# A change to a kernel

A Trainium2 kernel in raw Bass. Each change is traced through the code before it is run; then its result is given, and at the end why.

## The inputs

From the reference program:

~~~python
kernel_name = 'mk_early_fusion_d1_tok_img1024_r4_8daf4b'
~~~

The reference program's inputs, by name, type and shape:

~~~text
x: float32 [32, 3, 96, 96]
txt: float32 [32, 32, 256]
L0_tok_ln1_g: float32 [768]
L0_tok_ln1_b: float32 [768]
L0_tok_W_proj: float32 [768, 256]
L0_tok_b_proj: float32 [256]
L0_tok_ln2_g: float32 [256]
L0_tok_ln2_b: float32 [256]
L0_tok_cls_token: float32 [1, 1, 256]
L0_tok_pos_emb: float32 [1, 37, 256]
L0_attn_q_w: float32 [16, 64, 256]
L0_attn_q_b: float32 [16, 1, 64]
L0_attn_k_w: float32 [16, 64, 256]
L0_attn_k_b: float32 [16, 1, 64]
L0_attn_v_w: float32 [16, 64, 256]
L0_attn_v_b: float32 [16, 1, 64]
L0_attn_l_w: float32 [256, 1024]
L0_attn_l_b: float32 [1, 256]
L0_ffn_w_g: float32 [256, 8]
L0_ffn_c_fc: float32 [8, 256, 1024]
L0_ffn_c_proj: float32 [8, 1024, 256]
~~~

## The kernel

This version passes the check below. Parts that the changes do not touch are left out, as marked.

~~~python
from contextlib import ExitStack
import concourse.bass as bass
from concourse import mybir
F32 = mybir.dt.float32
F32R = mybir.dt.float32r
BF16 = mybir.dt.bfloat16
I32 = mybir.dt.int32
U32 = mybir.dt.uint32
ALU = mybir.AluOpType
ACT = mybir.ActivationFunctionType
AX = mybir.AxisListType.X
BATCH, SEQ, D = 32, 69, 256
NPATCH, NTXT, PD = 36, 32, 768
HEADS, HD = 16, 64
NEXP, FF, TOPK = 8, 1024, 2
TOKENS = BATCH * SEQ
CAP = TOPK * 5 * TOKENS // (4 * NEXP)
CAP += CAP % 2
# ... lines 19 to 22 left out
KF = FF // 128
PAIRS = HEADS // 2
PT = BATCH * NPATCH // 128
PIECE = 3 * HEADS * HD // 6
A_LN = 3
PBUF = 5
WARM = 4
NOW = 3
BPG = 4
GROUPS = BATCH // BPG
GT = BPG * SEQ
TPG = 3
TR = GT // TPG
TILES = GROUPS * TPG
NQKV = 3 * PAIRS
UNITS = 2 * BPG
BANKS = 4
EARLY = 4
LEAD = 2
RING = 4
EACH = 2 * BPG
# ... lines 44 to 51 stand in the diff
SPOTS = NEXP * PARTS * XT
PICKS = 11
PLACED = 4
SPREAD = 4
FOUND = 4
FAR = 1 << 15
def runs(first, count):
    found = []
    for b in range(BPG):
        n = 0
        while n < count:
            t, r = divmod(b * SEQ + first + n, TR)
            m = min(count - n, TR - r)
            found.append((b, n, r, t, m))
            n += m
    return found
def patch_runs(p):
    found = []
    for n in range(p * 128, (p + 1) * 128):
        b, r = divmod(n, NPATCH)
        t, row = divmod(b * SEQ + 1 + r, TR)
# ... lines 73 to 98 left out
def wait(eng, sem, step, f):
    assert step.k is None or f(step.i) >= 0
    if step.k is not None or f(step.i) > 0:
        eng.wait_ge(sem, step.of(f))
def wait_apart(eng, sem, step, f):
    wait(eng, sem, step, f)
    if step.k is not None:
        eng.nop(nofuse=True)
def bank_uses():
# ... lines 108 to 113 left out
    return {use: (n % BANKS, n // BANKS + 1) for n, use in enumerate(order)}
# ... lines 115 to 137 left out
def program(nc, patches, txt, ln1_g, ln1_b, w_proj, b_proj, ln2_g, ln2_b, cls, pos,
# ... lines 139 to 142 left out
    with ctx:
        def sb(name, shape, dt=F32, stack=ctx):
            return stack.enter_context(nc.sbuf_tensor(name, shape, dt))
        def sem(name):
            return ctx.enter_context(nc.semaphore(name))
# ... lines 148 to 155 left out
        xg = [held[0:XR, i * XT * ROW:(i + 1) * XT * ROW].rearrange("p (t n) -> p t n", n=ROW) for i in range(2)]
# ... lines 157 to 160 left out
        ones = sb("ones", [TR, XR], BF16)
# ... lines 162 to 167 left out
        spot = sb("spot", [TR, XR])
        place_of = sb("place_of", [XR, NEXP, XT])
# ... lines 170 to 180 left out
        part = sb("part", [TR, TOPK, TPG, NEXP])
# ... lines 182 to 184 left out
        carry = sb("carry", [XR, CHOICES])
# ... lines 186 to 189 left out
        in_row = sb("in_row", [TR, TPG * TOPK, XR], BF16)
        in_tile = sb("in_tile", [TR, TPG * TOPK, XT])
        tile_id = sb("tile_id", [TR, TPG * TOPK, PARTS, XT])
        in_spot = sb("in_spot", [TR, TPG * TOPK, NEXP, PARTS * XT], BF16)
        table = sb("table", [XR, TOPK * NEXP, PARTS, XT])
        token = sb("token", [XR, TOPK * NEXP, XT])
        second = sb("second", [XR, NEXP, XT])
        found = sb("found", [XR, NEXP, XT])
        found_ix = [sb(f"found_ix{i}", [XR, XT], I32) for i in range(2)]
        bmem = ctx.enter_context(ExitStack())
        wq_hi = sb("wq_hi", [128, KD, NQKV * 128], F32R, bmem)
        wq_lo = sb("wq_lo", [128, KD, NQKV * 128], F32R, bmem)
        wl_hi = sb("wl_hi", [128, PAIRS, D], F32R, bmem)
        wl_lo = sb("wl_lo", [128, PAIRS, D], F32R, bmem)
        qkv = [sb(f"qkv{i}", [128, 3, GT], F32, bmem) for i in range(RING)]
        with ExitStack() as rmem:
            raw0 = sb("raw0", [128, PAIRS * D + KP * D + 3 * PD], F32, rmem)
# ... lines 207 to 213 stand in the diff
        bq_sb = sb("bq_sb", [128, NQKV], F32, bmem)
        bl_sb = sb("bl_sb", [128, KD], F32, bmem)
        wg_sb = sb("wg_sb", [128, KD, NEXP], F32, bmem)
        wg_mid = sb("wg_mid", [128, KD, NEXP], F32, bmem)
        part_of = sb("part_of", [128, 128], F32, bmem)
        z_stat = sb("z_stat", [128, 6], F32, bmem)
        z_mv = [sb(f"z_mv{i}", [128, 2], F32, bmem) for i in range(2)]
        z_rs = [sb(f"z_rs{i}", [128, 1], F32, bmem) for i in range(2)]
        z_row = [sb(f"z_row{i}", [128, D], F32, bmem) for i in range(4)]
        g2_sb = sb("g2_sb", [128, D], F32, bmem)
        b2_sb = sb("b2_sb", [128, D], F32, bmem)
        bp_sb = sb("bp_sb", [2, D], F32, bmem)
        with ExitStack() as amem:
            pT_hi0 = sb("pT_hi0", [128, KP, 128], F32R, amem)
            pT_lo0 = sb("pT_lo0", [128, KP, 128], F32R, amem)
            a_stat = sb("a_stat", [128, 2, 6], F32, amem)
            a_mv = [sb(f"a_mv{i}", [128, 2], F32, amem) for i in range(4)]
            a_var = [sb(f"a_var{i}", [128, 1], F32, amem) for i in range(4)]
            stat_row = [sb(f"stat_row{i}", [2, 128], F32, amem) for i in range(2)]
            gain_bias = sb("gain_bias", [128, KP, 2], F32, amem)
            sums = sb("sums", [2, D], F32, amem)
            g1_sb = sb("g1_sb", [128, KP], F32, amem)
            b1_sb = sb("b1_sb", [128, KP], F32, amem)
            pT_hi = [pT_hi0, sb("pT_hi1", [128, KP, 128], F32R, amem)]
            pT_lo = [pT_lo0, sb("pT_lo1", [128, KP, 128], F32R, amem)]
            spin = sb("spin", [128, D], BF16, amem)
        flat0 = raw0[:, :]
        wq_raw = raw1[:, :].rearrange("p (k n) -> p k n", k=KD)
        wl_raw = flat0[:, 0:PAIRS * D].rearrange("p (k n) -> p k n", k=PAIRS)
        at = PAIRS * D
        wp_raw = flat0[:, at:at + KP * D].rearrange("p (k n) -> p k n", k=KP)
        at += KP * D
        patch = [flat0[:, at + i * PD:at + (i + 1) * PD] for i in range(3)] + [qkv[2 + i][:, :, :].rearrange("p c n -> p (c n)")[:, 0:PD] for i in range(2)]
        at += 2 * PD
        wp_hi = ctx0[0][:, :, :].rearrange("p c n -> p (c n)")[:, 0:KP * D].rearrange("p (k n) -> p k n", k=KP)
        wp_lo = ctx0[1][:, :, :].rearrange("p c n -> p (c n)")[:, 0:KP * D].rearrange("p (k n) -> p k n", k=KP)
# ... lines 250 to 261 stand in the diff
            xn = sb("xn", [TR, TPG, D], F32, smem)
            n_stat = sb("n_stat", [TR, TPG, 6], F32, smem)
            n_mv = sb("n_mv", [TR, TPG, 2], F32, smem)
            n_rs = sb("n_rs", [TR, TPG], F32, smem)
        bmem.close()
        with ExitStack() as cmem:
            raw_fc = sb("raw_fc", [128, KD, FF], F32, cmem)
            raw_pj = sb("raw_pj", [128, KF, D], F32, cmem)
            fc_hi = sb("fc_hi", [128, KD, FF], F32R, cmem)
            fc_lo = sb("fc_lo", [128, KD, FF], F32R, cmem)
            pj_hi = sb("pj_hi", [128, KF, D], F32R, cmem)
            pj_lo = sb("pj_lo", [128, KF, D], F32R, cmem)
            xe_hi = sb("xe_hi", [128, KD, CAP], F32R, cmem)
            xe_lo = sb("xe_lo", [128, KD, CAP], F32R, cmem)
# ... lines 276 to 282 stand in the diff
        s_wql = [sem(f"s_wql{i}") for i in range(6)]
        s_patch = [sem(f"s_patch{i}") for i in range(PBUF)]
        s_rows = [sem(f"s_rows{i}") for i in range(4)]
        s_spin, s_zeros, s_half, s_masks, s_n_rs, s_m_rs = (
            sem(n) for n in ("s_spin", "s_zeros", "s_half", "s_masks", "s_n_rs", "s_m_rs"))
        s_a_ln, s_a_std, s_z_rs, s_turned, s_stat, s_pT, s_pT_hi, s_pT_lo, s_z, s_z1, s_z_ln, s_zmul, s_zrow = (
            sem(n) for n in ("s_a_ln", "s_a_std", "s_z_rs", "s_turned", "s_stat", "s_pT", "s_pT_hi", "s_pT_lo", "s_z", "s_z1", "s_z_ln",
                             "s_zmul", "s_zrow"))
        s_wp_hi, s_wp_lo, s_wq_hi, s_wq_lo, s_wq_lo2, s_wl_hi, s_wl_lo, s_gb, s_cs, s_sums = (
            sem(n) for n in ("s_wp_hi", "s_wp_lo", "s_wq_hi", "s_wq_lo", "s_wq_lo2", "s_wl_hi", "s_wl_lo", "s_gb", "s_cs", "s_sums"))
        s_full = [sem(f"s_full{i}") for i in range(BANKS)]
        s_free = [sem(f"s_free{i}") for i in range(BANKS)]
        s_h, s_n_ln, s_xn, s_xT_hi, s_xT_lo = (sem(n) for n in ("s_h", "s_n_ln", "s_xn", "s_xT_hi", "s_xT_lo"))
        s_vt, s_score, s_top, s_sub, s_exp, s_zs, s_zi, s_val, s_ctx, s_c_hi, s_c_lo = (
            sem(n) for n in ("s_vt", "s_score", "s_top", "s_sub", "s_exp", "s_zs", "s_zi", "s_val", "s_ctx", "s_c_hi", "s_c_lo"))
        s_begun = sem("s_begun")
        s_h2, s_h2_out, s_m_ln, s_x2 = (sem(n) for n in ("s_h2", "s_h2_out", "s_m_ln", "s_x2"))
        s_pick, s_place, s_found, s_found_ix, s_chosen, s_rank, s_gap, s_egap, s_prob, s_ids, s_sent = (
            sem(n) for n in ("s_pick", "s_place", "s_found", "s_found_ix", "s_chosen", "s_rank", "s_gap", "s_egap",
                             "s_prob", "s_ids", "s_sent"))
        s_reach, s_in_row, s_spread, s_blank, s_parts = (
            sem(n) for n in ("s_reach", "s_in_row", "s_spread", "s_blank", "s_parts"))
        s_half_mid, s_half_gelu, s_half_hi, s_half_lo = (sem(n) for n in ("s_half_mid", "s_half_gelu", "s_half_hi", "s_half_lo"))
        s_part_of, s_wg_mid, s_last, s_denom, s_share = (sem(n) for n in ("s_part_of", "s_wg_mid", "s_last", "s_denom", "s_share"))
# ... lines 307 to 314 stand in the diff
            return bank, lambda i: USE[(kind, i + shift, c)][1]
        def f32(ap):
            return ap.bitcast(F32)
        every = rows[:, :, :].rearrange("p (g t) d -> p t g d", t=TPG)
        block = ctx.enter_context(nc.Block())
        @block.sync
        def _(sp):
            def load_patch(i):
                sp.dma_start(patch[i], patches[i]).then_inc(s_patch[i], 16)
            def load_wq(n):
                w = slice(n * PIECE, (n + 1) * PIECE)
                sp.dma_start(wq_raw[:, :, w], w_qkv.rearrange("(k p) n -> p k n", p=128)[:, :, w]).then_inc(s_wql[n], 16)
            def move_rows(i):
                sp.wait_ge(s_zrow, i + 1)
                for n, m, t, r in PATCH_RUNS[i]:
                    sp.dma_start(rows[r:r + m, t, :], z_row[i % 4][n:n + m, :]).then_inc(s_rows[i % 4], 16)
            sp.dma_start(ident[:, :], ident_in).then_inc(s_ident, 16)
            load_patch(0)
# ... lines 333 to 336 left out
            sp.wait_ge(s_zeros, 1)
# ... lines 338 to 346 left out
            for b in range(BPG):
                t, r = divmod(b * SEQ, TR)
# ... lines 349 to 404 left out
            sp.wait_ge(s_added, 16 * XT * NEXP)
        @block.gpsimd
        def _(pool):
# ... lines 408 to 412 left out
            pool.memset(pos_sb[:, :, :], 0.0).then_inc(s_zeros, 1)
# ... lines 414 to 419 left out
            pool.iota(carry[:, :], pattern=[[CAP - 1, TOPK], [0, NEXP]], base=0, channel_multiplier=0,
# ... lines 421 to 425 left out
            pool.iota(place_of[:, :, :], pattern=[[0, NEXP], [XR, XT]], base=0, channel_multiplier=1,
                      allow_small_or_imprecise_dtypes=True).then_inc(s_masks, 1)
            pool.iota(begins[:, :], pattern=[[XR, XT + 1]], base=0, channel_multiplier=0,
                      allow_small_or_imprecise_dtypes=True).then_inc(s_masks, 1)
            pool.iota(spot[:, :], pattern=[[1, XR]], base=-XR, channel_multiplier=0,
# ... lines 431 to 434 left out
            pool.memset(begins[:, XT:XT + 1], float(CAP)).then_inc(s_masks, 1)
# ... lines 436 to 439 left out
            def add_positions(st, shift):
                g = st.of(lambda i: i + shift)
                r = rows[:, g * TPG:(g + 1) * TPG, 0:D] if st.k is None else rows[:, bass.ds(g * TPG, TPG), 0:D]
                pool.tensor_tensor(r, r, pos_sb[:, :, :], ALU.add).then_inc(s_h, 1)
# ... lines 444 to 449 left out
            def shift_rows(i):
                z = z_row[i % 4][:, :]
                pool.wait_ge(s_zmul, i + 1)
                pool.tensor_tensor(z, z, b2_sb[:, :], ALU.add).then_inc(s_zrow, 1)
# ... lines 454 to 492 left out
            def root_mid(st, shift):
                if st.i + shift >= 1:
                    wait_apart(pool, s_sent, st, lambda i: 16 * (i + shift))
                root(m_rs[:, :], st, s_m_ln, lambda i: 3 * (i + shift + 1), s_m_rs)
# ... lines 497 to 499 left out
            def weigh(st, shift):
# ... lines 501 to 509 left out
                pool.tensor_tensor(prob[:, 1, :], prob[:, 0, :], e_gap[:, :], ALU.mult).then_inc(s_prob, 1)
                before(3)
                for k in range(TOPK):
                    pool.tensor_tensor(part[:, k, :, :], chosen[:, :, k, :],
                                       prob[:, k, :].unsqueeze(2).broadcast_to([TR, TPG, NEXP]), ALU.mult).then_inc(s_prob, 1)
                before(5)
                pool.tensor_tensor(sent[:, :, D + 1:], part[:, 0, :, :], part[:, 1, :, :], ALU.add).then_inc(s_prob, 1)
# ... lines 517 to 522 left out
            def spread(st, shift):
# ... lines 524 to 531 left out
                for n in range(PARTS):
                    pool.tensor_tensor(tile_id[:, :, n, :].rearrange("p (t k) s -> p t k s", k=TOPK),
                                       in_tile[:, :, :].rearrange("p (t k) s -> p t k s", k=TOPK),
                                       parts_of[:, t, n:n + 1].unsqueeze(3).broadcast_to([TR, TPG, TOPK, XT]), ALU.mult)\
# ... lines 536 to 540 left out
                pool.tensor_tensor(in_spot[:, :, :, :],
# ... lines 542 to 544 left out
                                   .broadcast_to([TR, TPG * TOPK, NEXP, PARTS * XT]), ALU.mult).then_inc(s_spread, 1)
            def weigh_last():
# ... lines 547 to 551 left out
                pool.tensor_tensor(gap[:, :], gap[:, :], m_rs[:, :], ALU.mult).then_inc(s_gap, 1)
# ... lines 553 to 555 left out
                pool.tensor_tensor(prob[:, 1, :], prob[:, 0, :], e_gap[:, :], ALU.mult).then_inc(s_share, 1)
                pool.wait_ge(s_share, 2)
                for k in range(TOPK):
                    pool.tensor_tensor(part[:, k, :, :], chosen[:, :, k, :],
                                       prob[:, k, :].unsqueeze(2).broadcast_to([TR, TPG, NEXP]), ALU.mult).then_inc(s_prob, 1)
                before(2)
                pool.tensor_tensor(sent[:, :, D + 1:], part[:, 0, :, :], part[:, 1, :, :], ALU.add).then_inc(s_prob, 1)
# ... lines 563 to 583 left out
            for i in range(2):
                pool.memset(xg[i][:, :, :], 0.0).then_inc(s_zeros, 1)
            pool.wait_ge(s_zeros, 3)
            pool.memset(xg[0][:, :, D:D + 1].bitcast(I32), FAR).then_inc(s_blank, 1)
            root_mid(Step(GROUPS), -1)
            weigh_last()
            spread(Step(GROUPS), -1)
            def fetch(st, shift):
                p = (st.i + shift) % 2
                if st.k is not None or st.i + shift > 0:
                    pool.memset(xg[p][:, :, D:D + 1].bitcast(I32), FAR).then_inc(s_blank, 1)
                wait(pool, s_blank, st, lambda i: i + shift + 1)
                wait_apart(pool, s_found_ix, st, lambda i: i + shift + 1)
                for t, n in enumerate(SIZES):
                    pool.indirect_dma_start(xg[p][0:n, t, :], None, x2_dram,
                                            bass.IndirectOffsetOnAxis(ap=found_ix[p][0:n, t:t + 1].bitcast(U32), axis=0),
                                            bounds_check=TOKENS - 1, oob_is_err=False).then_inc(s_xg[p][t * 2 // XT], 16)
                    if t == 0 and st.k is None and st.i + shift == 0:
                        pool.sem_inc(s_begun, 1)
# ... lines 603 to 608 stand in the diff
                if st.i == 0:
                    pool.wait_ge(s_h2_out, 16 * GROUPS)
                if st.i + 1 < NEXP:
                    fetch(st, 1)
                for t, n in enumerate(SIZES):
                    wait_apart(pool, s_yrow, st, lambda i: XT * i + t + 1)
                    pool.indirect_dma_start(out, bass.IndirectOffsetOnAxis(ap=xg[p][0:n, t, D:D + 1].bitcast(U32), axis=0),
                                            yrow[p][0:n, t, :], None, bounds_check=TOKENS - 1, oob_is_err=False,
                                            compute_op=ALU.add).then_inc(s_added, 16)
            sweep(pool, stage_d, NEXP, 1, 1, 2)
        @block.scalar
        def _(act):
            def high_patches(i):
                act.wait_ge(s_pT, i + 1)
                if i >= 2:
                    act.wait_ge(s_z, i - 1)
                for h in range(2):
                    act.activation(pT_hi[i % 2][:, 3 * h:3 * h + 3, :],
                                   pair[i % 2][:, h, 0:384].rearrange("p (k n) -> p k n", k=3), ACT.Copy).then_inc(s_pT_hi, 1)
            def put_stats(i):
# ... lines 629 to 631 left out
                act.activation(stat_row[i % 2][:, :], vt_ps[0:2, 0:128], ACT.Copy).then_inc(s_stat, 1)
            def scale_rows(i):
# ... lines 634 to 636 left out
                act.activation(z, z, ACT.Copy, scale=z_rs[i % 2][:, 0:1]).then_inc(s_zmul, 1)
# ... lines 638 to 641 left out
            def high_wq(n):
                w = slice(n * PIECE, (n + 1) * PIECE)
                act.wait_ge(s_wql[n], 16)
                act.activation(wq_hi[:, :, w], wq_raw[:, :, w], ACT.Copy).then_inc(s_wq_hi, 1)
# ... lines 646 to 651 left out
            def put_xT(st, shift, blocks=range(KD)):
                for c in blocks:
                    bank, nth = use("xt", st, shift, c)
                    wait(act, s_full[bank], st, nth)
                    act.activation(xT_hi[(st.i + shift) % 2][:, c, :], shared[bank][:, 0:GT], ACT.Copy).then_inc(s_xT_hi, 1)
# ... lines 657 to 661 left out
            def put_ctx(st, u):
                wait(act, s_ctx, st, lambda i: UNITS * i + u + 1)
                act.activation(ctx_hi[st.i % 2][:, u, :], ct_ps[:, 0:GT], ACT.Copy).then_inc(s_c_hi, 1)
# ... lines 665 to 673 left out
            def put_x2T(st, shift):
                for c in range(KD):
                    bank, nth = use("x2t", st, shift, c)
                    wait(act, s_full[bank], st, nth)
                    act.activation(x2T[:, c, :], shared[bank][:, 0:GT], ACT.Copy).then_inc(s_free[bank], 1)
# ... lines 679 to 681 left out
            for k in range(KP):
                act.activation(wp_hi[:, k, :], wp_raw[:, k, :], ACT.Copy, scale=g1_sb[:, k:k + 1]).then_inc(s_wp_hi, 1)
            for i in range(PT):
# ... lines 685 to 703 left out
                if i >= PT - 2:
                    act.wait_ge(s_wll, 16)
                    w = slice((i - PT + 2) * 4, (i - PT + 3) * 4)
                    act.activation(wl_hi[:, w, :], wl_raw[:, w, :], ACT.Copy).then_inc(s_wl_hi, 1)
# ... lines 708 to 714 left out
            def take_rows():
                act.wait_ge(s_m_ln, 3 * (GROUPS - 1) + 1)
                for n, (a, b) in enumerate(((0, 1), (1, TPG))):
                    bank, nth = USE[("ytr", GROUPS - 1, n)]
                    copied = act.activation(h2[:, a:b, :], shared[bank][0:TR, 0:(b - a) * D].rearrange("p (t d) -> p t d", d=D),
                                            ACT.Copy).then_inc(s_free[bank], 1)
# ... lines 721 to 750 left out
            def split_fc(st, shift, q):
                wait(act, s_fcl, st, lambda i: 16 * (i + shift + 1))
                wait(act, s_mid, st, lambda i: KF * (i + shift))
                w = slice(q * FF // 4, (q + 1) * FF // 4)
                act.activation(fc_hi[:, :, w], raw_fc[:, :, w], ACT.Copy).then_inc(s_fc_hi, 1)
            def split_pj(st, q):
                wait(act, s_pjl, st, lambda i: 16 * (i + 1))
                wait(act, s_y, st, lambda i: XT * i)
                w = slice(q * KF // 4, (q + 1) * KF // 4)
                act.activation(pj_hi[:, w, :], raw_pj[:, w, :], ACT.Copy).then_inc(s_pj_hi, 1)
            def put_xe(st, shift):
                for n in range(2 * KD):
                    c, h = n // 2, n % 2
                    wait(act, s_xe, st, lambda i: 2 * KD * (i + shift) + n + 1)
                    bank = (vt_ps, ct_ps)[h]
                    a, b = HALVES[h]
                    act.activation(xe_hi[:, c, a:b], bank[:, 0:b - a], ACT.Copy).then_inc(s_xe_hi, 1)
            for q in range(4):
                split_fc(Step(0), 0, q)
            def put_first(h):
                a, b = HALVES[h]
                for c in range(KD):
                    act.wait_ge(s_xe, KD * h + c + 1)
                    act.activation(xe_hi[:, c, a:b], (vt_ps, ct_ps)[c][:, 0:b - a], ACT.Copy).then_inc(s_xe_hi, 1)
# ... lines 775 to 777 left out
                if f >= 2:
                    act.wait_ge(s_half_lo, f - 1)
                act.activation(act_f[f % 2][:, a:b], pair[f % 2][:, 0, 0:b - a], ACT.Gelu).then_inc(s_half_gelu, 1)
            put_first(0)
            for f in range(EARLY):
                first_gelu(f)
            put_first(1)
            for f in range(EARLY, KF):
                first_gelu(f)
            def stage_d(st):
                first = st.i == 0 and st.k is None
                for f in range(KF):
                    wait(act, s_mid, st, lambda i: KF * i + f + 1)
                    wait(act, s_act_lo, st, lambda i: KF * i + f - 1)
                    if first and f < 2:
                        act.wait_ge(s_half_lo, KF - 1 + f)
                    for h, (a, b) in list(enumerate(HALVES))[first:]:
                        gelu = act.activation(act_f[f % 2][:, a:b], pair[f % 2][:, h, 0:b - a], ACT.Gelu)
# ... lines 796 to 805 stand in the diff
            def norm_patches(i):
                dve.wait_ge(s_patch[i % PBUF], 16 * (i // PBUF + 1))
                x = patch[i % PBUF]
                for h in range(2):
                    stats = dve.bn_stats(a_stat[:, h, :], x[:, h * 384:(h + 1) * 384])
                stats.then_inc(s_a_ln, 1)
                if i >= 4:
                    dve.wait_ge(s_turned, i - 3)
                dve.wait_ge(s_a_ln, A_LN * i + 1)
                dve.bn_aggr(a_mv[i % 4][:, :], a_stat[:, :, :].rearrange("p a b -> p (a b)")).then_inc(s_a_ln, 1)
                dve.wait_ge(s_a_ln, A_LN * i + 2)
                dve.tensor_scalar(a_var[i % 4][:, :], a_mv[i % 4][:, 1:2], EPS, None, ALU.add).then_inc(s_a_ln, 1)
            def low_patches(i):
                for h in range(2):
                    dve.wait_ge(s_pT_hi, 2 * i + h + 1)
                    dve.tensor_tensor(pT_lo[i % 2][:, 3 * h:3 * h + 3, :],
                                      pair[i % 2][:, h, 0:384].rearrange("p (k n) -> p k n", k=3),
                                      f32(pT_hi[i % 2][:, 3 * h:3 * h + 3, :]), ALU.subtract).then_inc(s_pT_lo, 1)
            def norm_z(i):
# ... lines 825 to 834 left out
                dve.scalar_tensor_tensor(z_rs[p][:, :], a_var[i % 4][:, :], EPS, z_mv[p][:, 1:2], ALU.mult, ALU.add).then_inc(s_z_ln, 1)
# ... lines 836 to 838 left out
                dve.scalar_tensor_tensor(z, raw, z_mv[p][:, 0:1], g2_sb[:, :], ALU.subtract, ALU.mult).then_inc(s_z1, 1)
# ... lines 840 to 844 left out
            def norm_in(st, shift):
                src = rows_of(st, shift)
                wait(dve, s_h, st, lambda i: i + shift + 1)
                for t in range(TPG):
                    stats = dve.bn_stats(n_stat[:, t, :], src[t])
# ... lines 850 to 855 left out
                dve.tensor_scalar(n_rs[:, :], n_mv[:, :, 1], EPS, None, ALU.add).then_inc(s_n_ln, 1)
# ... lines 857 to 860 left out
            def norm_in_end(st, shift):
                src = rows_of(st, shift)
                wait(dve, s_n_rs, st, lambda i: i + shift + 1)
                for t in range(TPG):
                    done = dve.tensor_scalar(xn[:, t, :], src[t], n_mv[:, t, 0:1], n_rs[:, t:t + 1],
                                             ALU.subtract, ALU.mult)
# ... lines 867 to 876 left out
            def take_max(st, u):
                sc = pair[0][0:SEQ, :, 0:GT].rearrange("s e (q k) -> s e q k", k=SEQ)
                tp = top[:, :].rearrange("s (e q) -> s e q", e=2)
# ... lines 880 to 884 left out
                dve.tensor_tensor(ex, sc, tp.unsqueeze(3).broadcast_to([SEQ, 2, BPG, SEQ]), ALU.subtract)\
                    .then_inc(s_sub, 1)
            def sum_exp(st, u):
                wait(dve, s_exp, st, lambda i: UNITS * i + u + 1)
                dve.tensor_reduce(zsum[:, :], expo[u % 2][:, :, :], AX, ALU.add).then_inc(s_zs, 1)
                wait(dve, s_zs, st, lambda i: UNITS * i + u + 1)
                dve.reciprocal(zinv[:, :], zsum[:, :]).then_inc(s_zi, 1)
            def weigh_values(st, u):
# ... lines 893 to 895 left out
                zi = zinv[:, :].rearrange("s (e q) -> s q e", e=2).unsqueeze(3).broadcast_to([SEQ, BPG, 2, HD])
                dve.tensor_tensor(vals[u % 2][:, :, :].rearrange("s (q e) d -> s q e d", e=2),
                                  vt_ps[0:SEQ, :].rearrange("s (q e d) -> s q e d", e=2, d=HD), zi, ALU.mult)\
# ... lines 899 to 908 left out
            def norm_last():
                last = GROUPS - 1
                for n, tiles in enumerate((range(1), range(1, TPG))):
                    bank, nth = USE[("ytr", last, n)]
                    dve.wait_ge(s_full[bank], nth)
                    for t in tiles:
                        at = (t - tiles[0]) * D
                        stats = dve.bn_stats(m_stat[:, t, :], shared[bank][0:TR, at:at + D])
                stats.then_inc(s_m_ln, 1)
                dve.wait_ge(s_m_ln, 3 * last + 1)
                for t in range(TPG):
                    stats = dve.bn_aggr(m_mv[:, t, :], m_stat[:, t, :])
                stats.then_inc(s_m_ln, 1)
                dve.wait_ge(s_m_ln, 3 * last + 2)
                dve.tensor_scalar(m_rs[:, :], m_mv[:, :, 1], EPS, None, ALU.add).then_inc(s_m_ln, 1)
# ... lines 924 to 926 left out
            def residual(st, shift):
                g = st.of(lambda i: i + shift)
                parts = ((0, 1), (1, TPG))
                for n, (a, b) in enumerate(parts):
                    bank, nth = use("ytr", st, shift, n)
                    wait(dve, s_full[bank], st, nth)
                    src = rows[:, g * TPG + a:g * TPG + b, 0:D] if st.k is None else rows[:, bass.ds(g * TPG + a, b - a), 0:D]
                    dve.tensor_tensor(h2[:, a:b, :], shared[bank][0:TR, 0:(b - a) * D].rearrange("p (t d) -> p t d", d=D),
                                      src, ALU.add).then_inc(s_free[bank], 1)
            def norm_mid(st, shift):
# ... lines 937 to 940 left out
                for t in range(TPG):
                    stats = dve.bn_stats(m_stat[:, t, :], h2[:, t, :])
                stats.then_inc(s_m_ln, 1)
                wait_apart(dve, s_m_ln, st, lambda i: 3 * (i + shift) + 1)
                for t in range(TPG):
                    stats = dve.bn_aggr(m_mv[:, t, :], m_stat[:, t, :])
                stats.then_inc(s_m_ln, 1)
                wait(dve, s_m_ln, st, lambda i: 3 * (i + shift) + 2)
                dve.tensor_scalar(m_rs[:, :], m_mv[:, :, 1], EPS, None, ALU.add).then_inc(s_m_ln, 1)
            def norm_mid_end(st, shift):
                wait(dve, s_m_rs, st, lambda i: i + shift + 1)
                wait(dve, s_h2, st, lambda i: i + shift + 1)
                for t in range(TPG):
                    done = dve.tensor_scalar(sent[:, t, 0:D], h2[:, t, :], m_mv[:, t, 0:1], m_rs[:, t:t + 1],
                                             ALU.subtract, ALU.mult)
# ... lines 956 to 963 left out
            def pick(st, shift, k):
                at = 6 * k
                src = (logits, rest)[k][:, :, :]
# ... lines 967 to 978 left out
                dve.tensor_reduce(best[:, k, :], src, AX, ALU.max).then_inc(s_pick, 1)
                before(at + 1)
                dve.tensor_tensor(is_top[:, :, :], src, wide(best[:, k, :]), ALU.is_equal).then_inc(s_pick, 1)
                before(at + 2)
                dve.scalar_tensor_tensor(cand[:, :, :], is_top[:, :, :], -float(NEXP), expert[:, :, :], ALU.mult, ALU.add)\
# ... lines 984 to 987 left out
                dve.scalar_tensor_tensor(chosen[:, :, k, :], expert[:, :, :], -float(NEXP), wide(first[:, k, :]),
                                         ALU.add, ALU.is_equal).then_inc(s_pick, 1)
                before(at + 5)
                if k == 0:
                    dve.scalar_tensor_tensor(rest[:, :, :], chosen[:, :, 0, :], -3.0e38, logits[:, :, :], ALU.mult, ALU.add)\
                        .then_inc(s_pick, 1)
                else:
                    dve.tensor_tensor(chosen_b[:, :, :], chosen[:, :, :, :].rearrange("p t k e -> p t (k e)"),
                                      sign[:, :, :].rearrange("p k e -> p (k e)").unsqueeze(1)
                                      .broadcast_to([TR, TPG, CHOICES]), ALU.mult).then_inc(s_chosen, 1)
            def take_counts(st, shift):
                bank, nth = use("rank", st, shift, 0)
                wait(dve, s_full[bank], st, nth)
                dve.tensor_tensor(rank[:, :, :], shared[bank][0:TR, 0:TPG * CHOICES].rearrange("p (t c) -> p t c", c=CHOICES),
                                  carry[0:TR, :].unsqueeze(1).broadcast_to([TR, TPG, CHOICES]), ALU.add).then_inc(s_rank, 1)
                wait(dve, s_rank, st, lambda i: i + shift + 1)
                dve.tensor_tensor(carry[:, :], carry[:, :], shared[bank][0:XR, TPG * CHOICES:(TPG + 1) * CHOICES], ALU.add)\
                    .then_inc(s_free[bank], 1)
            def put_place(st, shift):
# ... lines 1007 to 1010 left out
                dve.tensor_tensor(rank[:, :, :], rank[:, :, :], chosen[:, :, :, :].rearrange("p t k e -> p t (k e)"), ALU.mult)\
                    .then_inc(s_place, 1)
                before(1)
                dve.tensor_reduce(place[:, :], rank[:, :, :].rearrange("p t (k e) -> p (t k) e", e=NEXP), AX, ALU.add)\
# ... lines 1015 to 1019 left out
            def put_row(st, shift):
# ... lines 1021 to 1024 left out
                dve.tensor_reduce(tile_no[:, :], reached[:, :, 0:XT], AX, ALU.add).then_inc(s_place, 1)
                before(3)
                dve.scalar_tensor_tensor(row_no[:, :], tile_no[:, :], -float(XR), place[:, :], ALU.mult, ALU.add)\
                    .then_inc(s_place, 1)
                before(4)
                dve.tensor_tensor(in_row[:, :, :], row_no[:, :].unsqueeze(2).broadcast_to([TR, TPG * TOPK, XR]),
                                  spot[:, :].unsqueeze(1).broadcast_to([TR, TPG * TOPK, XR]), ALU.is_equal).then_inc(s_in_row, 1)
                wait(dve, s_free[bank], st, nth)
            def add_table(st, shift):
# ... lines 1034 to 1036 left out
                dve.tensor_tensor(flat, flat, shared[bank][0:XR, 0:TOPK * SPOTS], ALU.add).then_inc(s_free[bank], 1)
# ... lines 1038 to 1044 left out
            dve.tensor_scalar(gain_bias[:, :, 0], g1_sb[:, :], -1.0, None, ALU.mult).then_inc(s_gb, 1)
            dve.tensor_copy(gain_bias[:, :, 1], b1_sb[:, :]).then_inc(s_gb, 1)
            for k in range(KP):
                dve.wait_ge(s_wp_hi, k + 1)
                dve.scalar_tensor_tensor(wp_lo[:, k, :], wp_raw[:, k, :], g1_sb[:, k:k + 1], f32(wp_hi[:, k, :]),
                                         ALU.mult, ALU.subtract).then_inc(s_wp_lo, 1)
# ... lines 1051 to 1053 left out
            dve.tensor_tensor(sums[:, :], lone[1][0:2, 0:D], bp_sb[:, :], ALU.add).then_inc(s_sums, 1)
# ... lines 1055 to 1129 left out
            wide = [XR, NEXP, XT]
# ... lines 1131 to 1135 left out
            dve.scalar_tensor_tensor(token[:, :, :], table[:, :, 0, :], 128.0, table[:, :, 1, :], ALU.mult, ALU.add)\
                .then_inc(s_found, 1)
            dve.wait_ge(s_found, 2)
            dve.tensor_tensor(second[:, :, :], second[:, :, :], token[:, NEXP:, :], ALU.mult).then_inc(s_found, 1)
            dve.wait_ge(s_found, 3)
            dve.scalar_tensor_tensor(found[:, :, :], token[:, 0:NEXP, :], float(FAR), second[:, :, :], ALU.add, ALU.add)\
                .then_inc(s_found, 1)
            dve.wait_ge(s_found, FOUND)
            def index(st, shift):
                e = st.of(lambda i: i + shift)
                src = found[:, e, :] if st.k is None else found[:, bass.ds(e, 1), :].rearrange("p o t -> p (o t)")
                dve.tensor_copy(found_ix[(st.i + shift) % 2][:, :], src).then_inc(s_found_ix, 1)
# ... lines 1148 to 1152 left out
            def low_pj(st, q):
                wait(dve, s_pj_hi, st, lambda i: 4 * i + q + 1)
                w = slice(q * KF // 4, (q + 1) * KF // 4)
                dve.tensor_tensor(pj_lo[:, w, :], raw_pj[:, w, :], f32(pj_hi[:, w, :]), ALU.subtract).then_inc(s_pj_lo, 1)
            def low_xe(st, shift, c):
                for h in range(2):
                    n = 2 * c + h
                    a, b = HALVES[h]
                    wait(dve, s_xe_hi, st, lambda i: 2 * KD * (i + shift) + n + 1)
                    dve.tensor_tensor(xe_lo[:, c, a:b], (vt_ps, ct_ps)[h][:, 0:b - a], f32(xe_hi[:, c, a:b]), ALU.subtract)\
                        .then_inc(s_xe_lo, 1)
# ... lines 1164 to 1166 left out
            def low_first(h):
                a, b = HALVES[h]
                for c in range(KD):
                    dve.wait_ge(s_xe_hi, KD * h + c + 1)
                    dve.tensor_tensor(xe_lo[:, c, a:b], (vt_ps, ct_ps)[c][:, 0:b - a], f32(xe_hi[:, c, a:b]), ALU.subtract)\
                        .then_inc(s_xe_lo, 1)
            def first_act(f):
                a, b = HALVES[0]
                dve.wait_ge(s_half_gelu, f + 1)
                dve.tensor_copy(act_hi[:, f, a:b], act_f[f % 2][:, a:b]).then_inc(s_half_hi, 1)
                dve.wait_ge(s_half_hi, f + 1)
                dve.tensor_tensor(act_lo[:, f, a:b], act_f[f % 2][:, a:b], f32(act_hi[:, f, a:b]), ALU.subtract)\
                    .then_inc(s_half_lo, 1)
            low_first(0)
            dve.wait_ge(s_h2_out, 16 * GROUPS)
            for f in range(EARLY):
                first_act(f)
            low_first(1)
            for f in range(EARLY, KF):
                first_act(f)
            def stage_d(st):
                p = st.i % 2
                col = D + 1 + st.of(lambda i: i)
                if st.i + 1 < NEXP:
                    index(st, 1)
                def put_y(t):
# ... lines 1193 to 1199 stand in the diff
                    if f == 0:
                        wait(dve, s_y, st, lambda i: XT * i)
                    dve.tensor_copy(act_hi[:, f, w], act_f[f % 2][:, w]).then_inc(s_act_hi, 1)
                    wait(dve, s_act_hi, st, lambda i: KF * i + f + 1)
                    dve.tensor_tensor(act_lo[:, f, w], act_f[f % 2][:, w], f32(act_hi[:, f, w]), ALU.subtract)\
                        .then_inc(s_act_lo, 1)
                    if f < 4:
                        low_pj(st, f)
                more = st.i + 1 < NEXP
                for t in range(XT // 2):
                    if more:
                        low_fc(st, 1, t)
                    put_y(t)
                if more:
                    low_fc(st, 1, 3)
                    low_xe(st, 1, 0)
                put_y(3)
# ... lines 1217 to 1220 left out
                wait(dve, s_added, st, lambda i: 16 * XT * i)
# ... lines 1222 to 1225 left out
        def _(pe):
            def three(dst, terms, first=True, last=True):
                for n, (l_hi, l_lo, r_hi, r_lo) in enumerate(terms):
# ... lines 1229 to 1308 left out
            def turn_values(m):
# ... lines 1310 to 1312 left out
                for b in range(BPG):
                    done = pe.transpose(vt_ps[0:SEQ, b * 128:(b + 1) * 128], qkv[m % RING][:, 2, b * SEQ:(b + 1) * SEQ],
                                        ident[:, :])
                done.then_inc(s_vt, 1)
            def score(m):
# ... lines 1318 to 1320 left out
                for b in range(BPG):
                    s = slice(b * SEQ, (b + 1) * SEQ)
                    for e in range(2):
                        r = slice(HD * e, HD * (e + 1))
                        done = pe.matmul(pair[0][0:SEQ, e, s], qkv[m % RING][r, 1, s], qkv[m % RING][r, 0, s],
                                         start=True, stop=True)
                done.then_inc(s_score, 1)
            def context(st, u):
# ... lines 1329 to 1331 left out
                for b in range(BPG):
                    for e in range(2):
                        done = pe.matmul(ct_ps[HD * e:HD * (e + 1), b * SEQ:(b + 1) * SEQ], vals[u % 2][:, 2 * b + e, :],
# ... lines 1335 to 1370 left out
            def turn_y(st, shift):
                taken(st, "proj", shift, range(KD))
                for n, tiles in enumerate((range(1), range(1, TPG))):
# ... lines 1374 to 1395 left out
            def count(st, shift):
# ... lines 1397 to 1402 left out
                for b in range(TPG):
                    done = pe.matmul(shared[bank][0:XR, TPG * CHOICES:(TPG + 1) * CHOICES], ones[:, :],
                                     chosen_b[:, b, :], start=(b == 0), stop=(b == TPG - 1))
                done.then_inc(s_full[bank], 1)
            def tabulate(st, shift):
# ... lines 1408 to 1410 left out
                for k in range(TOPK):
                    for t in range(TPG):
                        c = t * TOPK + k
                        done = pe.matmul(shared[bank][0:XR, k * SPOTS:(k + 1) * SPOTS], in_row[:, c, :],
# ... lines 1415 to 1493 left out
            def turn_slots(st, shift, c):
                p = (st.i + shift) % 2
                for h in range(2):
                    n = 2 * c + h
                    wait(pe, s_xg[p][h], st, lambda i: 16 * XT // 2 * ((i + shift) // 2 + 1))
                    wait(pe, s_xe_lo, st, lambda i: 2 * KD * (i + shift) + n - 1)
                    for t in range(XT // 2):
                        m = SIZES[3 * h + t]
                        done = pe.transpose((vt_ps, ct_ps)[h][:, t * XR:t * XR + m],
                                            xg[p][0:m, 3 * h + t, c * 128:(c + 1) * 128], ident[0:m, 0:m])
                    done.then_inc(s_xe, 1)
            def turn_first(h):
                pe.wait_ge(s_xg[0][h], 16 * XT // 2)
                for c in range(KD):
                    if h:
                        pe.wait_ge(s_xe_lo, c + 1)
                    for t in range(XT // 2):
                        m = SIZES[3 * h + t]
                        done = pe.transpose((vt_ps, ct_ps)[c][:, t * XR:t * XR + m],
                                            xg[0][0:m, 3 * h + t, c * 128:(c + 1) * 128], ident[0:m, 0:m])
                    done.then_inc(s_xe, 1)
            def multiply(st, t, blocks):
                r = slice(t * XR, t * XR + SIZES[t])
# ... lines 1517 to 1522 stand in the diff
                return three(pair[f % 2][:, h, 0:b - a],
                             [(fc_hi[:, k, w], fc_lo[:, k, w], xe_hi[:, k, a:b], xe_lo[:, k, a:b]) for k in range(KD)])
            def expand_first(f):
                if f >= 2:
                    pe.wait_ge(s_half_gelu, f - 1)
                expand(f, 0).then_inc(s_half_mid, 1)
            turn_first(0)
            pe.wait_ge(s_fc_hi, 4)
            for _ in range(8):
                pe.matmul(pair[0][:, 0, 0:D], fc_hi[:, 0, 0:128], fc_hi[:, 0, 0:D], start=True, stop=True)
            pe.wait_ge(s_xe_lo, KD)
            pe.wait_ge(s_fc_lo, 4)
            for f in range(EARLY):
                expand_first(f)
            turn_first(1)
            for f in range(EARLY, KF):
                expand_first(f)
            def stage_d(st):
                first = st.i == 0 and st.k is None
                wait(pe, s_xe_lo, st, lambda i: 2 * KD * (i + 1))
                wait(pe, s_fc_lo, st, lambda i: 4 * (i + 1))
                for f in range(KF):
                    wait(pe, s_gelu, st, lambda i: KF * i + f - 1)
                    if f == 0:
                        wait(pe, s_yrow, st, lambda i: XT * i - 2)
                    for h in range(first, 2):
                        done = expand(f, h)
                    done.then_inc(s_mid, 1)
                wait(pe, s_pj_lo, st, lambda i: 4 * (i + 1))
                if first:
                    pe.wait_ge(s_half_lo, KF)
                for t in range(2):
                    wait(pe, s_yrow, st, lambda i: XT * i + t - 1)
                together = 1 if st.i == NEXP - 1 and st.k is None else 2
                for f in range(KF):
                    wait(pe, s_act_lo, st, lambda i: KF * i + f + 1)
                    for t in range(together):
                        done = multiply(st, t, range(f, f + 1))
                        if f == KF - 1:
                            done.then_inc(s_y, 1)
                for t in range(together, 2):
                    multiply(st, t, range(KF)).then_inc(s_y, 1)
                for t in range(2, XT):
                    if t in (3, 4) and st.i + 1 < NEXP:
# ... lines 1567 to 1573 stand in the diff
           L0_attn_v_w, L0_attn_v_b, L0_attn_l_w, L0_attn_l_b, L0_ffn_w_g, L0_ffn_c_fc, L0_ffn_c_proj):
    import numpy as np
    import concourse.bacc as bacc
    from concourse.bass_utils import run_bass_kernel_spmd
    def blocks(w):
        return np.asarray(w).reshape(PAIRS, 128, -1)
    TOKEN_NO = np.arange(TOKENS).reshape(TILES, TR).T
    side = 96 // 16
    p = np.asarray(x).reshape(BATCH, 3, side, 16, side, 16).transpose(0, 2, 4, 3, 5, 1)
    p = p.reshape(PT, 128, PD)
    q, k, v = blocks(L0_attn_q_w), blocks(L0_attn_k_w), blocks(L0_attn_v_w)
    w_qkv = np.stack([q, k, v], 1).reshape(NQKV, 128, D).transpose(2, 0, 1).reshape(D, NQKV * 128)
    q, k, v = blocks(L0_attn_q_b), blocks(L0_attn_k_b), blocks(L0_attn_v_b)
    b_qkv = np.stack([q, k, v], 1).reshape(NQKV, 128).T
    inputs = dict(
        patches=p, txt=txt, ln1_g=np.asarray(L0_tok_ln1_g).reshape(KP, 128).T,
        ln1_b=np.asarray(L0_tok_ln1_b).reshape(KP, 128).T, w_proj=L0_tok_W_proj,
        b_proj=np.asarray(L0_tok_b_proj).reshape(1, D), ln2_g=np.asarray(L0_tok_ln2_g).reshape(1, D),
# ... lines 1592 to 1604 left out
    return r.results[0]["out"].reshape(BATCH, SEQ, D)
~~~

## The check

Each version is built for the chip and then run in the instruction-level simulator with its race detector on. The run must end, and the outputs must be finite and agree with the reference within bounds. A version can fail by a data race, a semaphore race, a deadlock, NaN or inf, wrong values, a read of memory that it has not written, or a refusal by the build. The simulator fills memory that was never written with NaN and refuses most reads of bytes that still belong to an earlier tile.

## Change 1, to the kernel above

~~~diff
--- before.py
+++ after.py
@@ -44,8 +44,9 @@
 ALL = UNITS * GROUPS
 ROW = D + 1 + NEXP
 XT = 6
-XR = -(-CAP // (2 * XT)) * 2
+XR = 128
 SIZES = [min(XR, CAP - t * XR) for t in range(XT)]
+SHORT = SIZES[-1]
 HALVES = ((0, XT // 2 * XR), (XT // 2 * XR, CAP))
 CHOICES = TOPK * NEXP
 PARTS = 2
@@ -207,7 +208,11 @@
         ctx1 = [sb(f"ctx1_{i}", [128, PAIRS, GT], F32R, bmem) for i in range(2)]
         h2 = sb("h2", [128, TPG, D], F32, bmem)[0:TR, :, :]
         yT = sb("yT", [128, KD, GT], F32, bmem)
-        sb("rest_of_raw0", [128, 152], F32, bmem)
+        top = sb("top", [SEQ, EACH], F32, bmem)
+        m_stat = sb("m_stat", [TR, TPG, 6], F32, bmem)
+        m_mv = sb("m_mv", [TR, TPG, 2], F32, bmem)
+        m_rs = sb("m_rs", [TR, TPG], F32, bmem)
+        sb("rest_of_raw0", [128, 104], F32, bmem)
         raw1 = sb("raw1", [128, KD * NQKV * 128], F32, bmem)
         ctx0 = [sb(f"ctx0_{i}", [128, PAIRS, GT], F32R, bmem) for i in range(2)]
         ctx_hi, ctx_lo = [ctx0[0], ctx1[0]], [ctx0[1], ctx1[1]]
@@ -250,12 +255,8 @@
         with ExitStack() as smem:
             expo = [sb(f"expo{i}", [SEQ, EACH, SEQ], F32, smem) for i in range(2)]
             vals = [sb(f"vals{i}", [SEQ, EACH, HD], F32, smem) for i in range(2)]
-            top = sb("top", [SEQ, EACH], F32, smem)
             zsum = sb("zsum", [SEQ, EACH], F32, smem)
             zinv = sb("zinv", [SEQ, EACH], F32, smem)
-            m_stat = sb("m_stat", [TR, TPG, 6], F32, smem)
-            m_mv = sb("m_mv", [TR, TPG, 2], F32, smem)
-            m_rs = sb("m_rs", [TR, TPG], F32, smem)
             xT_hi = [sb(f"xT_hi{i}", [128, KD, GT], F32R, smem) for i in range(2)]
             xT_lo = [sb(f"xT_lo{i}", [128, KD, GT], F32R, smem) for i in range(2)]
             x2T = raw1[:, KD * GT:2 * KD * GT].rearrange("p (k n) -> p k n", k=KD)
@@ -276,7 +277,9 @@
             act_f = [sb(f"act_f{i}", [128, CAP], F32, cmem) for i in range(2)]
             act_hi = sb("act_hi", [128, KF, CAP], F32R, cmem)
             act_lo = sb("act_lo", [128, KF, CAP], F32R, cmem)
+            act_short = sb("act_short", [128, KF, 2, 64], F32R, cmem)
             yrow = [sb(f"yrow{i}", [XR, XT, D], F32, cmem) for i in range(2)]
+            y_low = sb("y_low", [SHORT, D], F32, cmem)
         s_const, s_wp, s_gain, s_bp, s_small, s_wll, s_pos, s_ident, s_class, s_text = (
             sem(n) for n in ("s_const", "s_wp", "s_gain", "s_bp", "s_small", "s_wll", "s_pos", "s_ident", "s_class", "s_text"))
         s_texts = sem("s_texts")
@@ -307,8 +310,9 @@
         s_fcl, s_pjl, s_fc_hi, s_fc_lo, s_pj_hi, s_pj_lo = (
             sem(n) for n in ("s_fcl", "s_pjl", "s_fc_hi", "s_fc_lo", "s_pj_hi", "s_pj_lo"))
         s_xg = [[sem(f"s_xg{i}_{h}") for h in range(2)] for i in range(2)]
-        s_xe, s_xe_hi, s_xe_lo, s_mid, s_gelu, s_act_hi, s_act_lo, s_y, s_yrow, s_added = (
-            sem(n) for n in ("s_xe", "s_xe_hi", "s_xe_lo", "s_mid", "s_gelu", "s_act_hi", "s_act_lo", "s_y", "s_yrow", "s_added"))
+        s_xe, s_xe_hi, s_xe_lo, s_mid, s_gelu, s_act_hi, s_act_lo, s_y, s_yrow, s_added, s_y_low, s_y_sum, s_short = (
+            sem(n) for n in ("s_xe", "s_xe_hi", "s_xe_lo", "s_mid", "s_gelu", "s_act_hi", "s_act_lo", "s_y", "s_yrow", "s_added",
+                             "s_y_low", "s_y_sum", "s_short"))
         y_banks = [lone[0], lone[1], pair[0][:, 0, :], pair[0][:, 1, :], lone[0], lone[1]]
         def use(kind, step, shift, c):
             bank = USE[(kind, step.i + shift, c)][0]
@@ -603,6 +607,7 @@
             pool.wait_ge(s_sent, 16 * (GROUPS - 1))
             pool.wait_ge(s_last, 32)
             fetch(Step(0), 0)
+            pool.memset(f32(act_short[:, :, :, SHORT:]), 0.0).then_inc(s_zeros, 1)
             def stage_d(st):
                 p = st.i % 2
                 wait_apart(pool, s_added, st, lambda i: 16 * XT * i)
@@ -796,10 +801,18 @@
                     gelu.then_inc(s_gelu, 1)
                     if f < 4:
                         split_pj(st, f)
+                wait(act, s_act_lo, st, lambda i: KF * (i + 1))
+                wait(act, s_y, st, lambda i: XT * i)
+                for n, part in enumerate((act_hi, act_lo)):
+                    copied = act.activation(act_short[:, :, n, 0:SHORT], f32(part[:, :, CAP - SHORT:CAP]), ACT.Copy)
+                copied.then_inc(s_short, 1)
                 if st.i + 1 < NEXP:
                     for q in range(4):
                         split_fc(st, 1, q)
                     put_xe(st, 1)
+                wait(act, s_y, st, lambda i: XT * (i + 1))
+                wait(act, s_yrow, st, lambda i: XT * i)
+                act.activation(y_low[:, :], y_banks[XT - 1][64:64 + SHORT, 0:D], ACT.Copy).then_inc(s_y_low, 1)
             sweep(act, stage_d, NEXP, 1, 1, 2)
         @block.vector
         def _(dve):
@@ -1193,7 +1206,13 @@
                     wait(dve, s_y, st, lambda i: XT * i + t + 1)
                     n = SIZES[t]
                     w = xg[p][0:n, t, col:col + 1] if st.k is None else xg[p][0:n, t, bass.ds(col, 1)]
-                    dve.tensor_scalar(yrow[p][0:n, t, :], y_banks[t][0:n, 0:D], w, None, ALU.mult).then_inc(s_yrow, 1)
+                    src = y_banks[t][0:n, 0:D]
+                    if t == XT - 1:
+                        wait(dve, s_y_low, st, lambda i: i + 1)
+                        src = yrow[p][0:n, t, :]
+                        dve.tensor_tensor(src, y_banks[t][0:n, 0:D], y_low[:, :], ALU.add).then_inc(s_y_sum, 1)
+                        wait(dve, s_y_sum, st, lambda i: i + 1)
+                    dve.tensor_scalar(yrow[p][0:n, t, :], src, w, None, ALU.mult).then_inc(s_yrow, 1)
                 w = slice(*HALVES[1]) if st.i == 0 and st.k is None else slice(0, CAP)
                 for f in range(KF):
                     wait(dve, s_gelu, st, lambda i: KF * i + f + 1)
@@ -1517,6 +1536,15 @@
                 return three(y_banks[t][0:SIZES[t], 0:D],
                              [(act_hi[:, f, r], act_lo[:, f, r], pj_hi[:, f, :], pj_lo[:, f, :]) for f in blocks],
                              first=blocks[0] == 0, last=blocks[-1] == KF - 1)
+            def multiply_short(st):
+                wait(pe, s_short, st, lambda i: i + 1)
+                if st.i == 0:
+                    pe.wait_ge(s_zeros, 4)
+                for f in range(KF):
+                    for n, w in enumerate((pj_hi, pj_lo)):
+                        done = pe.matmul(y_banks[XT - 1][:, 0:D], act_short[:, f, :, :].rearrange("p n s -> p (n s)"), w[:, f, :],
+                                         start=(f == 0 and n == 0), stop=(f == KF - 1 and n == 1))
+                return done
             def expand(f, h):
                 a, b = HALVES[h]
                 w = slice(f * 128, (f + 1) * 128)
@@ -1567,7 +1595,8 @@
                         turn_slots(st, 1, t - 3)
                     if t >= 4:
                         wait(pe, s_yrow, st, lambda i: XT * i + t - 3)
-                    multiply(st, t, range(KF)).then_inc(s_y, 1)
+                    done = multiply(st, t, range(KF)) if t < XT - 1 else multiply_short(st)
+                    done.then_inc(s_y, 1)
             sweep(pe, stage_d, NEXP, 1, 1, 2)
 def kernel(x, txt, L0_tok_ln1_g, L0_tok_ln1_b, L0_tok_W_proj, L0_tok_b_proj, L0_tok_ln2_g, L0_tok_ln2_b,
            L0_tok_cls_token, L0_tok_pos_emb, L0_attn_q_w, L0_attn_q_b, L0_attn_k_w, L0_attn_k_b,
~~~

### Trace

1. The hunks in order.
- `XR` becomes 128 and `SHORT = SIZES[-1]` is added. This touches every `[XR, ...]` tensor, `SIZES` and `HALVES`.
- `top`, `m_stat`, `m_mv`, `m_rs` move from `smem` into `bmem` behind `yT`; `rest_of_raw0` goes from 152 to 104.
- The same four leave `smem`.
- New in `cmem`: `act_short` [128, 8, 2, 64] F32R and `y_low` [SHORT, 256].
- New semaphores: `s_y_low`, `s_y_sum`, `s_short`.
- GpSimd: a memset of `act_short[..., SHORT:]`, incrementing `s_zeros`.
- ScalarE: two copies into `act_short`, one copy of `y_banks[5][64:64+SHORT]` into `y_low`.
- VectorE `put_y`: for `t == 5`, an add and then the scaling in place.
- TensorE: `multiply_short`, 16 matmuls into `y_banks[5]` = `lone[1]`.
- TensorE `stage_d`: `t == 5` calls it.

2. Shapes. `TOKENS` = 2208, `CAP` = 22080 // 32 = 690. The old `XR` is ceil(690/12)·2 = 116. Now `SIZES` = [128, 128, 128, 128, 128, 50], `SHORT` = 50 ≤ 64 and `HALVES` = (0, 384), (384, 690). In `turn_slots`, half 1 writes columns 0:128, 128:256 and 256:306, which equals `b - a` = 306. Half 0 writes 384 columns, within 512. `begins` is 0, 128, …, 640, then `CAP`. `carry[0:TR]` needs 92 ≤ 128, and it holds.

3. The padding. `TPG` = 3, `EACH` = 8: `top` 8, `m_stat` 18, `m_mv` 6, `m_rs` 3 words, 35 in total. Padded to 32 bytes each they take 8+24+8+8 = 48 words, and 152 − 104 = 48. The constant agrees under that padding, so `raw1` keeps its offset behind `raw0`. `raw0` is 2048+1536+2304 = 5888 words; `ctx1` 4416 + `h2` 768 + `yT` 552 + 152 = 5888. The four tensors now lie at words 5736 to 5783 of `raw0`, inside `patch[2]` (words 5120 to 5887). Can a patch still be in use when `top` is written? `take_max` follows scores that depend on all of VectorE's `norm_patches` and `low_patches` for the rows used; its waits stand in left-out lines. `h2` and `yT` cover words 4416 to 5735, the same patch buffers. The lines that end phase A are not printed.

4. Space. `spot`, `ones` and `in_row` grow by 12 columns: 48 + 24 + 144 bytes. `cmem` gains 4096 + 1024 bytes. The `bmem` side shrinks by 192 bytes from `smem`. The `cmem` total is about 8+8+16+16 KiB, 11 KiB of `xe`, 5.4 of `act_f`, 43 of `act_hi`/`act_lo`, 12 of `yrow` and 5 new, roughly 125 KiB, below the `bmem` extent. The persistent part is not fully printed.

5. What lies under the new `cmem` tensors? In words: `raw_fc` to `pj_lo` 12288, `xe` 2760 (to 15048), `act_f` about 1392 (to about 16440), `act_hi`/`act_lo` 11040 (to about 27480), `act_short` 1024 (to about 28504), `yrow` 3072 (to about 31576), `y_low` to about 31832. In `bmem`: `wq` 24576, `wl` 4096 (to 28672), `qkv` 3312+ (to about 32000). So `act_short` overlays `wl_lo` (26624 to 28672), and `y_low` overlays `qkv[3]`. The `raw0` region, holding `m_rs`, starts at about 32000 and stays clear of `cmem`.

6. The memset against `wl_lo`. TensorE reads `wl_lo` in the last group's projection. The memset stands after `pool.wait_ge(s_sent, 16 * (GROUPS - 1))`, `pool.wait_ge(s_last, 32)` and the `s_found_ix` wait in `fetch`. `found_ix` follows the table of the last group, which follows the routing, `turn_y` and `taken(st, "proj", ...)`. The chain orders the projection's reads before the memset. The memset writes through the `f32` view, SBUF only, legal for GpSimd. The tensor is F32R and is read by a matmul; the Trainium skill does not say that a float32 view as writer is refused.

7. `s_zeros`. The printed increments are `pos_sb` (1), two `xg` memsets (2, 3) and the new one (4). GpSimd itself waits `s_zeros >= 3` before going on, so only the new memset can give 4. `pe.wait_ge(s_zeros, 4)` at `st.i == 0` closes the first read. The value only rises, so a repeat of the wait inside the loop passes.

8. The ScalarE copies into `act_short`. Expert 0: `s_act_lo >= 8`, no `s_y` wait. Columns 640:690 are in half 1, written by VectorE's `stage_d` loop; `act_lo` for f = 7 is issued after the wait `s_act_hi >= 8`, so both parts are complete. Expert 3: `s_act_lo >= 32`, `s_y >= 18`; increment 18 comes from `multiply_short` of expert 2, so its reads have ended. Expert 7: 64 and 42. Only the second copy increments `s_short`; the Trainium skill, PSUM page, gives the ScalarE queue as strict FIFO and says engine-attached updates fire on completion.

9. Can VectorE overwrite `act_hi` under those copies? For expert i+1 it waits `s_y >= 6(i+1)` at `f == 0`. That increment follows `wait(pe, s_short, ... i + 1)`, which closes it.

10. The arithmetic. The stationary operand is [128, 128]: columns 0:50 hi, 64:114 lo, the rest zero. Output rows 0:50 hold hi·(pj_hi+pj_lo), rows 64:114 hold lo·(pj_hi+pj_lo). `start` stands on the first matmul only, all 128 partitions are written, and 256 columns fit one bank. The sum of both row sets is the full product.

11. The bank `lone[1]`. Before `multiply_short`, `s_yrow >= 6i + 2` (t = 5) frees it from `put_y(1)`. ScalarE reads it after `s_y >= 6(i+1)`. VectorE reads it only after `s_y_low >= i + 1`, so the two reads do not overlap. The next writer is `multiply(st, 1, ...)` of expert i+1 after `s_yrow >= 6(i+1) + 1 - 1`, the increment of `put_y(5)`, which follows both reads. The ScalarE copy reads 50 partitions from 64 and writes from partition 0; the Trainium skill, SBUF page, says only that partitions come from dim 0. Both starts are quadrant starts.

12. `y_low` and `yrow`. ScalarE waits `s_yrow >= 6i` before overwriting `y_low`, and that increment follows the add through `s_y_sum`. The add has one PSUM input and one SBUF input, both from partition 0. `wait(dve, s_y_sum, ... i + 1)` orders the in-place scaling. The wait `s_added >= 96i` at line 1221 is printed before the left-out tail; the call of `put_y(5)` is not printed.

13. Deadlock. ScalarE order for expert i: gelus, `act_short`, `split_fc`, `put_xe(i+1)`, then `s_y >= 6(i+1)`. `put_xe` n = 2, 3 needs `turn_slots` at t = 4, which needs `s_xe_lo` from `low_xe(st, 1, 0)`, issued before `put_y(3)`. TensorE at t = 5 needs `s_short`, given earlier, and `s_yrow >= 6i + 2`. VectorE's `put_y(5)` needs `s_y_low`, which needs `put_xe` finished, `s_y` and `s_yrow >= 6i`, which expert i-1 has given. `put_xe` waits on `s_xe` alone. `split_fc` needs `s_mid >= 8(i+1)`, already reached. No cycle appears.

14. Weighing. No fault follows from the printed lines. The riskiest new access is ScalarE's read of `lone[1][64:114]` beside VectorE and TensorE, closed by `wait(dve, s_y_low, st, lambda i: i + 1)` and the `s_yrow` waits. Residual risks are a refusal over the float32 memset of an F32R operand and the overlay of `top` on `patch[2]`. The version should pass.

Verdict before the run: it passes the check (chance of passing: 66 in 100).

### Result

The version passed the check. It also gave the right result on a Trainium2 chip.

## Why change 1 passed

A near version read memory that it had not written, or went out of bounds:

~~~text
RuntimeError: Attempt to read data for sbuf tensor act_short (id: 135) accessed memory that's potentially conflicting with
  - raw1 (line 146, 
~~~

From that version to this one:

~~~diff
--- before.py
+++ after.py
@@ -608,4 +608,5 @@
             pool.wait_ge(s_last, 32)
             fetch(Step(0), 0)
+            pool.memset(f32(act_short[:, :, :, SHORT:]), 0.0).then_inc(s_zeros, 1)
             def stage_d(st):
                 p = st.i % 2
@@ -1538,4 +1539,6 @@
             def multiply_short(st):
                 wait(pe, s_short, st, lambda i: i + 1)
+                if st.i == 0:
+                    pe.wait_ge(s_zeros, 4)
                 for f in range(KF):
                     for n, w in enumerate((pj_hi, pj_lo)):
~~~

The weakest place is the padding of `act_short`. `multiply_short` reads it whole, `act_short[:, f, :, :].rearrange("p n s -> p (n s)")`, which is 128 columns. The ScalarE copies write only `act_short[:, :, n, 0:SHORT]`, columns 0:50 of each 64. The other 14 columns per half have one writer, `pool.memset(f32(act_short[:, :, :, SHORT:]), 0.0).then_inc(s_zeros, 1)`. It gives the fourth `s_zeros` increment, and `pe.wait_ge(s_zeros, 4)` puts it before the first matmul.

The near version lacks both lines. Its message names a read of `act_short` that conflicts with `raw1`: `cmem` is allocated after `bmem.close()`, so the unwritten bytes still belong to the earlier tensor. The message does not name the instruction; the matmul in `multiply_short` is the only reader of `act_short` in the diff. The rule is the checker's: every byte that this matmul reads must first be written under the new name.

The padding columns feed only output partitions 50:64 and 114:128 of `y_banks[XT - 1]`. The printed readers take 0:50 and 64:114, so the stale bytes would likely not reach the output on a chip (not run).

The memset may overwrite `raw1` because `wq_raw`, the printed view beneath `act_short` (`x2T` holds words 552 to 1103 of `raw1`, and `act_short` begins near word 1880), is consumed upstream of the routing that yields `found_ix`, and `fetch` waits on `s_found_ix` first. Part of that chain is in left-out lines.

The trace in hindsight. The forecast was right. Step 7 decided it: fourth `s_zeros` increment, `pe.wait_ge(s_zeros, 4)`.

Step 5, "`act_short` overlays `wl_lo`", is false: the message names `raw1`. It counted `wq` twice over: each `wq` is 2·3072 = 6144 words, so both are 12288, not 24576. `raw0` starts near 19696 and `raw1` spans about 25584 to 31728, which holds `act_short`. "stays clear of `cmem`" is false too: `m_rs`, near word 25480, lies under `act_lo` (about 21960 to 27480). "`y_low` overlays `qkv[3]`" is false as well: `y_low` lies over the end of `raw1` and the start of `ctx0[0]`. Step 6 therefore tested the wrong tensor, though its `s_found_ix` chain also follows the `wq_raw` readers.

Step 14 ranked the bank read riskiest, not the padding. Steps 3, 6 and 12 rested on left-out lines. The build settles the float32 memset and the partition-64 copy.

To carry over. When a new padded tensor is allocated over freed memory and a matmul reads it whole, check that every padding column has a writer under the new name and that the reader is ordered after that writer, as here by a wait on its increment. Recount the offsets to find which earlier tensor lies beneath it.
